# A change to a kernel

A Trainium2 kernel in raw Bass. Each change is traced through the code before it is run; then its result is given, and at the end why.

## The inputs

From the reference program:

~~~python
kernel_name = 'mk_sandwich_d1_jaxref_r2_701821'
_drawn_inputs = setup_inputs
def setup_inputs(seed: int=0):
    np.random.seed(seed)
    _w = jnp.asarray
    def _L0_attn_setup():
        import jax, jax.numpy as jnp
        import numpy as np
        B, S, H, NH = (8, 2048, 512, 16)
        HD = H // NH
        EPS_ATTN = 1e-06
        EPS_LN = 1e-12
        key = jax.random.key(seed)
        ks = jax.random.split(key, 10)
        s = 1.0 / np.sqrt(H)
        return {'input_tensor': jax.random.normal(ks[0], (B, S, H), dtype=jnp.float32), 'attention_mask': jnp.zeros((B, S), dtype=jnp.int32), 'Wq': jax.random.normal(ks[1], (H, H), dtype=jnp.float32) * s, 'bq': jnp.zeros((H,), dtype=jnp.float32), 'Wk': jax.random.normal(ks[2], (H, H), dtype=jnp.float32) * s, 'bk': jnp.zeros((H,), dtype=jnp.float32), 'Wv': jax.random.normal(ks[3], (H, H), dtype=jnp.float32) * s, 'bv': jnp.zeros((H,), dtype=jnp.float32), 'Wd': jax.random.normal(ks[4], (H, H), dtype=jnp.float32) * s, 'bd': jnp.zeros((H,), dtype=jnp.float32), 'gamma': jnp.ones((H,), dtype=jnp.float32), 'beta': jnp.zeros((H,), dtype=jnp.float32)}
    _L0_attn_in = _L0_attn_setup()
    def _L0_ffn_setup():
        import jax, jax.numpy as jnp
        import numpy as np
        B, N, D = (4, 1024, 512)
        SPARSITY = 0.01
        key = jax.random.key(seed)
        k1, k2, k3 = jax.random.split(key, 3)
        x = jax.random.normal(k1, (B, N, D), dtype=jnp.float32)
        spatial = jax.random.normal(k2, (D, D), dtype=jnp.float32) * 0.02
        freq = jnp.fft.fft(spatial, axis=-1)
        k = int(D * SPARSITY)
        mag = jnp.abs(freq)
        kth = jax.lax.top_k(mag, k)[0][:, -1:]
        w_sparse = jnp.where(mag >= kth, freq, 0.0 + 0j)
        bias = jax.random.normal(k3, (D,), dtype=jnp.float32) * 0.01
        return {'x': x, 'w_freq_real': jnp.real(w_sparse).astype(jnp.float32), 'w_freq_imag': jnp.imag(w_sparse).astype(jnp.float32), 'bias': bias}
    _L0_ffn_in = _L0_ffn_setup()
    _d = {'L0_attn_input_tensor': _L0_attn_in['input_tensor'], 'L0_attn_attention_mask': _L0_attn_in['attention_mask'], 'L0_attn_Wq': _L0_attn_in['Wq'], 'L0_attn_bq': _L0_attn_in['bq'], 'L0_attn_Wk': _L0_attn_in['Wk'], 'L0_attn_bk': _L0_attn_in['bk'], 'L0_attn_Wv': _L0_attn_in['Wv'], 'L0_attn_bv': _L0_attn_in['bv'], 'L0_attn_Wd': _L0_attn_in['Wd'], 'L0_attn_bd': _L0_attn_in['bd'], 'L0_attn_gamma': _L0_attn_in['gamma'], 'L0_attn_beta': _L0_attn_in['beta'], 'L0_ffn_w_freq_real': _L0_ffn_in['w_freq_real'], 'L0_ffn_w_freq_imag': _L0_ffn_in['w_freq_imag'], 'L0_ffn_bias': _L0_ffn_in['bias']}
    _x0 = _d['L0_attn_input_tensor']
    _d['L0_attn_input_tensor'] = jax.random.normal(jax.random.fold_in(jax.random.key(seed), 1), (8, 2048, 512), dtype=_x0.dtype)
    del _x0
    return _d
def setup_inputs(seed=0):
    import zlib
    import numpy as np
    out = dict(_drawn_inputs(seed))
    spreads = {'L0_attn_bq': (0.0, 2.0),
     'L0_attn_bk': (0.0, 2.0),
     'L0_attn_bv': (0.0, 0.1),
     'L0_attn_bd': (0.0, 0.1),
     'L0_attn_gamma': (1.0, 0.2),
     'L0_attn_beta': (0.0, 0.1)}
    factors = {'L0_attn_Wq': 8.0, 'L0_attn_Wk': 8.0, 'L0_attn_Wv': 4.908, 'L0_ffn_bias': 21.837}
    for name, (base, spread) in spreads.items():
        noise = np.random.default_rng([zlib.crc32(name.encode()), seed]).standard_normal(out[name].shape)
        drawn = base * np.exp(spread * noise) if base else spread * noise
        out[name] = jnp.asarray(drawn.astype(out[name].dtype))
    for name, factor in factors.items():
        out[name] = (out[name] * factor).astype(out[name].dtype)
    return out
~~~

## The kernel

This version passes the check below. Parts that the changes do not touch are left out, as marked.

~~~python
from contextlib import ExitStack
import concourse.bass as bass
from concourse import mybir
P = 128
TPG = 4
F32 = mybir.dt.float32
F32R = mybir.dt.float32r
I32 = mybir.dt.int32
U32 = mybir.dt.uint32
ALU = mybir.AluOpType
ACT = mybir.ActivationFunctionType
EPS_LN = 1e-5
EPS_INNER = 1e-12
EPS_ATTN = 1e-6
RSQRT_MAGIC = 1597463007
NEWTON = 3
def ticks(i, c):
    return c * 4 + (i - 3)
def two_back(i, c):
    return c * 4 - 4 if i < 2 else c * 4 + (i - 5)
def steps(b, i, c):
    return c * 4 + (i - 3) + b * 3
def back(i, c, n):
    return (i - n, c) if i >= n else (i - n + TPG, c - 1)
def wait(eng, sem, count):
    if isinstance(count, int) and count <= 0:
        return
    eng.wait_ge(sem, count + 1)
def wait_apart(eng, sem, value, settled, least):
    eng.wait_ge(settled, least)
    eng.wait_ge(sem, value + 1)
def build(nc, x, wq, wk, wv, wd, bq, bk, bv, bd, gamma, beta, wr, wi, fbias, dft, consts, spread_f, out):
    ROWS, D = x.shape
    C = D // P
    B = 8
    NG = ROWS // (B * P * TPG)
    NH = 16
    GR = TPG * P
    assert C == 4 and NG == 4 and D == 512 and GR == 512
    with ExitStack() as ctx:
        def sb(name, shape, dt=F32):
            return ctx.enter_context(nc.sbuf_tensor(name, shape, dt))
        def sem(name):
            return ctx.enter_context(nc.semaphore(name))
        def sems(name):
            return [sem(f"{name}{i}") for i in range(TPG)]
# ... lines 47 to 107 left out
        banks = [ctx.enter_context(nc.psum_tensor(f"bank{i}", [P, D], F32)) for i in range(8)]
# ... lines 109 to 114 left out
        def setup_sems(names):
            return [sem(n) for n in names.split()]
        def made_by(names):
            return [sem(n) for n in names.split()]
# ... lines 119 to 138 left out
        def start(eng, made):
            for one in made:
                eng.sem_inc(one, 1)
        chunked = lambda a: a.rearrange("(c p) n -> p c n", p=P)
        block = ctx.enter_context(nc.Block())
        @block.sync
        def _(sp):
            start(sp, by_sp)
            def load_xa(i, c, first_row):
                wait(sp, x1f_ok[i], c - 1)
                sp.dma_start(xa[:, i, :], x[bass.ds(first_row + i * P, P), :]).then_inc(xa_in[i], 16)
            def load_xb(i, c, first_row):
                wait(sp, x2_ok[i], c - 1)
                sp.dma_start(xb[:, i, :], x[bass.ds(first_row + i * P, P), :]).then_inc(xb_in[i], 16)
            def store(i, c, first_row):
                wait(sp, fin_ok, ticks(i, c))
                sp.dma_start(out[bass.ds(first_row + i * P, P), :], x2[:, i, :]).then_inc(out_st[i], 16)
# ... lines 156 to 173 left out
            def batch(b, last):
# ... lines 175 to 177 left out
                for g in range(NG):
                    wrapped = last and g == NG - 1
                    for i in range(TPG):
                        load_xa(i, b * NG + (g + 2), 0 if wrapped else row + (g + 1) * GR)
                for k in range(NG * TPG + TPG):
                    g, i = divmod(k, TPG)
# ... lines 184 to 193 left out
        def _(pool):
# ... lines 195 to 198 left out
            def x1lo(i, c):
                wait(pool, x1hi_ok, ticks(i, c))
                pool.tensor_tensor(x1_lo[i], x1f[:, i, :], x1_hi[i], ALU.subtract).then_inc(x1lo_ok[i], 1)
            def kacc(i, c, b):
                wait(pool, k_ok, ticks(i, c))
                wait(pool, kacc_zero, b + 1)
                if i:
                    wait(pool, kacc_ok, ticks(i - 1, c))
                else:
                    wait(pool, kacc_ok, c * 4 - 4)
                pool.tensor_tensor(k_acc[:], k_acc[:], k_f[:, i % 2, :], ALU.add).then_inc(kacc_ok, 1)
            def affine(i, c):
                wait(pool, n_ok, ticks(i, c))
                pool.tensor_tensor(h[:, i % 2, :], h[:, i % 2, :], gamma_bc[:], ALU.mult).then_inc(gam_ok, 1)
                wait(pool, gam_ok, ticks(i, c))
                pool.tensor_tensor(h[:, i % 2, :], h[:, i % 2, :], beta_bc[:], ALU.add).then_inc(gb_ok, 1)
            def q_low(i, c, g):
                wait(pool, qhi_ok, ticks(i, c))
                s = slice(i * P, (i + 1) * P)
                pool.tensor_tensor(act_T[:, 1, :, s], q_T[:, :, bass.ds(g * GR + i * P, P)], act_T[:, 0, :, s],
                                   ALU.subtract).then_inc(qlo_ok, 1)
# ... lines 220 to 246 left out
        def _(act):
            start(act, by_act)
            def copy(dst, src):
                return act.activation(dst, src, ACT.Copy)
            def make_x1f(i, c):
                wait(act, ln1_ok, c)
                wait(act, x1t_ps[i], c - 1)
                wait(act, x1lo_ok[i], c - 1)
                act.activation(x1f[:, i, :], xa[:, i, :], ACT.Identity, bias=nm1[:, i:i + 1], scale=r1[:, i:i + 1]).then_inc(x1f_ok[i], 1)
            def xt_hi(i, c):
                wait(act, x1t_ps[i], c)
                wait(act, k_ps[i], c - 1)
                copy(act_T[:, 0, :, i * P:(i + 1) * P], t_ps[i % 2][:].rearrange("p (c n) -> p c n", c=C)).then_inc(xthi, 1)
            def exp_q(u, c):
                wait(act, q_ps, ticks(u, c))
                wait(act, q_ok, two_back(u, c))
                act.activation(e_q[:, u % 2, :], mm_ps[u % 2][:], ACT.Relu, bias=nbq_col[:, u:u + 1], scale=-1.0).then_inc(rq_ok, 1)
                wait(act, rq_ok, ticks(u, c))
                act.activation(e_q[:, u % 2, :], e_q[:, u % 2, :], ACT.Exp, scale=-1.0).then_inc(eq_ok, 1)
            def split_x1(i, c, b):
                wait(act, kx_done, c * 4 - 4)
                wait(act, y_ps, b * (NG * TPG))
                wait(act, x1f_ok[i], c)
                copy(x1_hi[i], x1f[:, i, :]).then_inc(x1hi_ok, 1)
            def exp_k(i, c):
                wait(act, k1_ok, ticks(i, c))
                wait(act, k_ok, two_back(i, c))
                act.activation(e_k[:, i % 2, :], k1[:, i % 2, :], ACT.Relu, bias=eps_col[:, 2:3], scale=-1.0).then_inc(rk_ok, 1)
                wait(act, rk_ok, ticks(i, c))
                act.activation(e_k[:, i % 2, :], e_k[:, i % 2, :], ACT.Exp, scale=-1.0).then_inc(ek_ok, 1)
            def split_k(i, c):
                wait(act, k_ok, ticks(i, c))
                wait(act, kx_done, two_back(i, c))
                copy(k_hi[:, i % 2, :], k_f[:, i % 2, :]).then_inc(khi_ok, 1)
            def copy_den(c):
                wait(act, d_ps, c)
                wait(act, dt_ps, c - 1)
                copy(den_sb, den_ps[0:NH, :]).then_inc(den_ok, 1)
            def z_hi(c):
                wait(act, zt_ps, c)
                wait(act, zb_done, c * 4 - 4)
                copy(z_hl[:, 0, :], den_ps[0:NH, :]).then_inc(zhi_ok, 1)
            def q_hi(i, c, g, before):
                wait(act, qp_ok, c * 4)
                wait(act, hs_done, before)
                copy(act_T[:, 0, :, i * P:(i + 1) * P], q_T[:, :, bass.ds(g * GR + i * P, P)]).then_inc(qhi_ok, 1)
            def root(j, i, c):
                wait(act, mv_ok[j], ticks(i, c))
                eps = 0 if j else 1
                act.activation(sd[:, j:j + 1], mv[:, j, 1:2], ACT.Sqrt, bias=eps_col[:, eps:eps + 1]).then_inc(sd_ok[j], 1)
            def normalise(j, dst, src, done):
                act.activation(dst, src, ACT.Identity, bias=nm[:, j:j + 1], scale=rs[:, j:j + 1]).then_inc(done, 1)
            def make_n(i):
                normalise(0, h[:, i % 2, :], h[:, i % 2, :], n_ok)
            def make_u(i):
                normalise(1, h[:, i % 2, :], h[:, i % 2, :], u_ok)
            def make_x3(i, c):
                wait(act, x3t_ps, two_back(i, c))
                normalise(2, x3[:, i % 2, :], x2[:, i, :], x3_ok)
            def x3_hi(i, c):
                wait(act, x3t_ps, ticks(i, c))
                wait(act, y_ps, two_back(i, c))
                copy(x3_T[:, i % 2, 0, :, :], t_ps[i % 2][:].rearrange("p (c n) -> p c n", c=C)).then_inc(x3hi, 1)
            def y_root(i, c):
                wait(act, y_ps, ticks(i, c))
                act.activation(junk, mm_ps[i % 2][:], ACT.Square, accum_out=ssq[:, i % 2:i % 2 + 1]).then_inc(ysq_ok, 1)
                wait(act, ysq_ok, ticks(i, c))
                act.activation(sd_y[:, i % 2:i % 2 + 1], ssq[:, i % 2:i % 2 + 1], ACT.Sqrt, bias=eps_col[:, 0:1], scale=1.0 / D).then_inc(sdy_ok, 1)
            act.wait_ge(pre, 3)
            for n, w in enumerate((w_qT, w_kT)):
                act.wait_ge(w_in3, 16 * (n + 1))
                copy(w[:, 0], x1f[:]).then_inc(split_hi, 1)
            for n in range(C):
                act.wait_ge(m1_ps, 2 * n + 1)
                copy(p_T[:, n, :], banks[0 + 2 * (n % 2)][:]).then_inc(m1_act, 1)
            for n in range(C):
                act.wait_ge(m2_c, n + 1)
                copy(w_m[:, 0, n, :], work[:, 4 + n, :]).then_inc(m2_hi, 1)
            act.wait_ge(setup_done, 1)
            for i in range(TPG):
                make_x1f(i, 1)
            for i in range(TPG):
                xt_hi(i, 1)
            def phase1(c, b, more):
                exp_q(0, c)
                exp_q(1, c)
                split_x1(0, c, b)
                split_x1(1, c, b)
                exp_q(2, c)
                split_x1(2, c, b)
                split_x1(3, c, b)
                exp_q(3, c)
                make_x1f(0, c + 1)
                make_x1f(1, c + 1)
                for i in range(TPG):
                    exp_k(i, c)
                    if i < 2:
                        make_x1f(i + 2, c + 1)
                    if more:
                        xt_hi(i, c + 1)
                    split_k(i, c)
            def slot(i, c, b, prev, coming=None, den=None, z=None):
                one, two, three, four = (back(i, c, n) if prev or i >= n else None for n in (1, 2, 3, 4))
                if coming is not None:
                    q_hi(*coming)
                if den is not None:
                    copy_den(den)
                if two:
                    root(2, *two)
                if three:
                    x3_hi(*three)
                root(0, i, c)
                if one:
                    root(1, *one)
                wait(act, nm_ok, steps(b, i, c))
                make_n(i)
                if z is not None:
                    z_hi(z)
                if four:
                    y_root(*four)
                if one:
                    make_u(one[0])
                if two:
                    make_x3(*two)
            def phase2(c, b, g, prev, more):
                done = c * 4 - 4
                slot(0, c, b, prev, (1, c, g, done), c + 1 if more else None)
                slot(1, c, b, prev, (2, c, g, done), None, c + 1 if more else None)
                slot(2, c, b, prev, (3, c, g, done))
                slot(3, c, b, prev, (0, c + 1, g + 1, c * 4 - 3) if more else None)
            def phase2_end(c, b):
                root(2, 2, c)
                x3_hi(1, c)
                wait(act, nm_ok, steps(b, 0, c + 1))
                make_x3(2, c)
                y_root(0, c)
                x3_hi(2, c)
                y_root(1, c)
                root(1, 3, c)
                wait(act, nm_ok, steps(b, 1, c + 1))
                make_u(3)
                xt_hi(0, c + 1)
                xt_hi(1, c + 1)
                root(2, 3, c)
                wait(act, nm_ok, steps(b, 2, c + 1))
                make_x3(3, c)
                y_root(2, c)
                x3_hi(3, c)
                xt_hi(2, c + 1)
                xt_hi(3, c + 1)
                y_root(3, c)
            with act.Fori(0, B) as b:
                with act.Fori(0, NG - 1) as g:
                    phase1(act.snap(b * NG + g + 1), b, True)
                c3 = act.snap(b * NG + NG)
                phase1(c3, b, False)
                wait(act, kx_done, c3 * 4)
                for j in (0, 2):
                    copy(kx_T[:, j, :], kx_ps[j][:]).then_inc(kx_act, 1)
                c0 = act.snap(b * NG + 1)
                copy_den(c0)
                z_hi(c0)
                for u in range(C):
                    wait(act, kvw_ps, b * C + (u + 1))
                    copy(kvw[:, 0, u, :], banks[u][:]).then_inc(kvwhi, 1)
                q_hi(0, c0, 0, c0 * 4 - 4)
                phase2(c0, b, 0, False, True)
                with act.Fori(1, NG - 1) as g:
                    phase2(act.snap(b * NG + g + 1), b, g, True, True)
                c3 = act.snap(b * NG + NG)
                phase2(c3, b, NG - 1, True, False)
                phase2_end(c3, b)
        @block.vector
        def _(dve):
            start(dve, by_dve)
            dve.wait_ge(w_in2, 16 * 8)
            dve.tensor_scalar(bk1_bc[:], bk1_bc[:], 1.0, None, ALU.add)
            dve.tensor_scalar(bq1_col[:], bq_col[:], 1.0, None, ALU.add)
            dve.tensor_scalar(nbq_col[:], bq_col[:], -1.0, None, ALU.mult)
            dve.wait_ge(w_in, 16 * 6)
            dve.tensor_tensor(cols[:, 0:1], ident[:, 0:1], ident[:, 1:2], ALU.add)
            dve.tensor_tensor(cols[:, 1:2], ident[:, 2:3], ident[:, 3:4], ALU.add).then_inc(cols_ok, 1)
            dve.wait_ge(cols_ok, 1)
            for n in range(2):
                dve.tensor_scalar(pick[:, n, :], ones, cols[:, n:n + 1], None, ALU.mult)
            dve.tensor_copy(spread[:], den_sb.rearrange("h (u n) -> h u n", u=C))
            for n, w in enumerate((w_qT, w_kT)):
                dve.wait_ge(split_hi, n + 1)
                dve.tensor_tensor(w[:, 1], x1f[:], w[:, 0], ALU.subtract).then_inc(split_done, 1)
            for n in range(C):
                dve.wait_ge(m1_ps, 2 * n + 2)
                dve.tensor_copy(r_T[:, n, :], banks[1 + 2 * (n % 2)][:]).then_inc(m1_dve, 1)
            setup_steps = [0]
            def link(ins):
                setup_steps[0] += 1
                ins.then_inc(m2_out, 1)
                dve.wait_ge(m2_out, setup_steps[0])
            def centre(dst, src, scale):
                link(dve.bn_stats(bn[:, 0, :], src))
                link(dve.bn_aggr(mv[:, 0, :], bn[:, 0, :]))
                return dve.tensor_scalar(dst, src, mv[:, 0, 0:1], scale, ALU.subtract, ALU.mult)
            for n in range(C):
                dve.wait_ge(m2_ps, n + 1)
                centre(work[:, 4 + n, :], banks[4 + n % 2][:], 1.0 / D).then_inc(m2_c, 1)
                dve.wait_ge(m2_hi, n + 1)
                link(dve.tensor_tensor(w_m[:, 1, n, :], work[:, 4 + n, :], w_m[:, 0, n, :], ALU.subtract))
            fb, bd_b, acc, hi_f = x1f[:, 0, :], x1f[:, 1, :], x1f[:, 2, :], x1f[:, 3, :]
            dve.wait_ge(w_in3, 16 * 4)
            link(centre(fb, fb, 1.0))
            link(dve.memset(acc, 0.0))
            for n, bias in enumerate((fb, bd_b)):
                link(dve.tensor_copy(bias_rows[:], bias))
                link(dve.tensor_copy(hi_f, bias_rows[:]))
                link(dve.tensor_tensor(bias, bias, hi_f, ALU.subtract))
                for part, row in ((hi_f, 2 * n), (bias, 2 * n + 1)):
                    link(dve.scalar_tensor_tensor(out=acc, in0=part, scalar=ident[:, row:row + 1], in1=acc, op0=ALU.mult, op1=ALU.add))
            dve.tensor_copy(bias_rows[:], acc).then_inc(setup_done, 1)
            def ln1_stats(i, c):
                dve.wait_ge(xa_in[i], c * 16)
                dve.bn_stats(stats[:, i, :], xa[:, i, :]).then_inc(ln1_bn, 1)
            LN1_STEPS = 2 + 3 * NEWTON + 2
            def ln1_finish(c, g=None):
                n = [0]
                def step(ins):
                    n[0] += 1
                    ins.then_inc(dve_ln1, 1)
                    dve.wait_ge(dve_ln1, (c - 1) * LN1_STEPS + n[0])
                dve.wait_ge(ln1_bn, c * 4)
                if g is not None:
                    dve.tensor_copy(r1_all[:, bass.ds(g * TPG, TPG)], r1[:])
                for i in range(TPG):
                    ins = dve.bn_aggr(mv1[:, i, :], stats[:, i, :])
                step(ins)
                v, y, a = nr[:, 0, :], nr[:, 1, :], nr[:, 2, :]
                step(dve.tensor_scalar(v, mv1[:, :, 1], EPS_LN, None, ALU.add))
                step(dve.tensor_scalar(a.bitcast(U32), v.bitcast(U32), 1, None, ALU.logical_shift_right))
                wait(dve, x1f_ok[3], c - 1)
                step(dve.tensor_scalar(y.bitcast(I32), a.bitcast(I32), -1, RSQRT_MAGIC, ALU.mult, ALU.add))
                for s in range(NEWTON):
                    step(dve.scalar_tensor_tensor(out=a, in0=y, scalar=-0.5, in1=v, op0=ALU.mult, op1=ALU.mult))
                    step(dve.tensor_tensor(a, a, y, ALU.mult))
                    last = s == NEWTON - 1
                    step(dve.scalar_tensor_tensor(out=r1[:] if last else y, in0=a, scalar=1.5, in1=y, op0=ALU.add, op1=ALU.mult))
                assert n[0] == LN1_STEPS
                dve.scalar_tensor_tensor(out=nm1[:], in0=mv1[:, :, 0], scalar=-1.0, in1=r1[:], op0=ALU.mult,
                                         op1=ALU.mult).then_inc(ln1_ok, 1)
            def xt_lo(i, c):
                wait(dve, xthi, ticks(i, c))
                s = slice(i * P, (i + 1) * P)
                dve.tensor_tensor(act_T[:, 1, :, s], t_ps[i % 2][:].rearrange("p (c n) -> p c n", c=C),
                                  act_T[:, 0, :, s], ALU.subtract).then_inc(xtlo, 1)
            def q_feature(u, c, g):
                wait(dve, eq_ok, ticks(u, c))
                dve.scalar_tensor_tensor(out=q_T[:, u, bass.ds(g * GR, GR)], in0=mm_ps[u % 2][:], scalar=bq1_col[:, u:u + 1],
                                         in1=e_q[:, u % 2, :], op0=ALU.add, op1=ALU.max).then_inc(q_ok, 1)
            def k_bias(i, c):
                wait(dve, k_ps[i], c)
                wait(dve, ek_ok, two_back(i, c))
                dve.tensor_tensor(k1[:, i % 2, :], mm_ps[i % 2][:], bk1_bc[:], ALU.add).then_inc(k1_ok, 1)
            def k_feature(i, c):
                wait(dve, ek_ok, ticks(i, c))
                wait(dve, kacc_ok, two_back(i, c))
                wait(dve, khi_ok, two_back(i, c))
                dve.tensor_tensor(k_f[:, i % 2, :], e_k[:, i % 2, :], k1[:, i % 2, :], ALU.max).then_inc(k_ok, 1)
            def k_low(i, c):
                wait(dve, khi_ok, ticks(i, c))
                dve.tensor_tensor(k_lo[:, i % 2, :], k_f[:, i % 2, :], k_hi[:, i % 2, :], ALU.subtract).then_inc(klo_ok, 1)
            def phase1(c, g, more):
                for i in range(TPG):
                    ln1_stats(i, c + 1)
                q_feature(0, c, g)
                ln1_finish(c + 1, g)
                for u in range(1, C):
                    q_feature(u, c, g)
                k_bias(0, c)
                for i in range(TPG):
                    k_feature(i, c)
                    if more:
                        xt_lo(i, c + 1)
                    if i + 1 < TPG:
                        k_bias(i + 1, c)
                    k_low(i, c)
            def invert(c):
                wait(dve, dt_ps, c)
                wait(dve, zt_ps, c - 1)
                dve.reciprocal(z_row[:, :, 0:NH], zrow_ps[:, 0:TPG * NH].rearrange("p (t h) -> p t h", h=NH)).then_inc(z_ok, 1)
            def z_low(c):
                wait(dve, zhi_ok, c)
                dve.tensor_tensor(z_hl[:, 1, :], den_ps[0:NH, :], z_hl[:, 0, :], ALU.subtract).then_inc(zlo_ok, 1)
            def q_scaled(u, c, g):
                wait(dve, zb_done, ticks(u, c))
                rows = bass.ds(g * GR, GR)
                dve.tensor_tensor(q_T[:, u, rows], zb_ps[u % 2][:], q_T[:, u, rows], ALU.mult).then_inc(qp_ok, 1)
            def residual(i, c):
                wait(dve, hs_done, ticks(i, c))
                dve.wait_ge(xb_in[i], c * 16)
                wait(dve, r1g_ok, c)
                dve.scalar_tensor_tensor(out=h[:, i % 2, :], in0=xb[:, i, :], scalar=r1_g[:, i:i + 1], in1=hs_ps[i % 2][:],
                                         op0=ALU.mult, op1=ALU.add).then_inc(h_ok, 1)
            def stats_of(j, src):
                dve.bn_stats(bn[:, j, :], src).then_inc(bn_ok[j], 1)
            def moments(j, i, c):
                wait_apart(dve, bn_ok[j], ticks(i, c), pre, 3)
                dve.bn_aggr(mv[:, j, :], bn[:, j, :]).then_inc(mv_ok[j], 1)
            def scales(first, end, root_of, tile, step):
                wait(dve, sd_ok[root_of], tile)
                dve.reciprocal(rs[:, first:end], sd[:, first:end]).then_inc(rs_ok, 1)
                wait(dve, rs_ok, step)
                dve.scalar_tensor_tensor(out=nm[:, first:end], in0=mv[:, first:end, 0], scalar=-1.0, in1=rs[:, first:end],
                                         op0=ALU.mult, op1=ALU.mult).then_inc(nm_ok, 1)
            def add_x(i, c):
                wait(dve, u_ok, ticks(i, c))
                wait(dve, out_st[i], c * 16 - 16)
                dve.tensor_tensor(x2[:, i, :], xb[:, i, :], h[:, i % 2, :], ALU.add).then_inc(x2_ok[i], 1)
            def x3_low(i, c):
                wait(dve, x3hi, ticks(i, c))
                dve.tensor_tensor(x3_T[:, i % 2, 1, :, :], t_ps[i % 2][:].rearrange("p (c n) -> p c n", c=C),
                                  x3_T[:, i % 2, 0, :, :], ALU.subtract).then_inc(x3lo, 1)
            def finish(i, c):
                wait(dve, sdy_ok, ticks(i, c))
                dve.reciprocal(rs_y[:, i % 2:i % 2 + 1], sd_y[:, i % 2:i % 2 + 1]).then_inc(rsy_ok, 1)
                wait(dve, rsy_ok, ticks(i, c))
                dve.scalar_tensor_tensor(out=x2[:, i, :], in0=mm_ps[i % 2][:], scalar=rs_y[:, i % 2:i % 2 + 1],
                                         in1=x2[:, i, :], op0=ALU.mult, op1=ALU.add).then_inc(fin_ok, 1)
            def stats_u(i, c):
                wait(dve, gb_ok, ticks(i, c))
                stats_of(1, h[:, i % 2, :])
            def stats_x2(i, c):
                wait(dve, x2_ok[i], c)
                stats_of(2, x2[:, i, :])
            def slot(i, c, b, prev, z=None):
                one, two, three, four = (back(i, c, n) if prev or i >= n else None for n in (1, 2, 3, 4))
                if two:
                    wait(dve, x2_ok[two[0]], two[1])
                residual(i, c)
                if two:
                    stats_of(2, x2[:, two[0], :])
                wait(dve, h_ok, ticks(i, c))
                stats_of(0, h[:, i % 2, :])
                if two:
                    moments(2, *two)
                if one:
                    stats_u(*one)
                moments(0, i, c)
                if three:
                    x3_low(*three)
                if one:
                    moments(1, *one)
                    scales(0, 3 if two else 2, 1, ticks(*one), steps(b, i, c))
                else:
                    scales(0, 1, 0, ticks(i, c), steps(b, i, c))
                if z is not None:
                    z_low(z)
                if four:
                    finish(*four)
                if one:
                    add_x(*one)
            def phase2(c, b, g, prev, more):
                dve.tensor_copy(r1_g[:], r1_all[:, bass.ds(g * TPG, TPG)]).then_inc(r1g_ok, 1)
                slot(0, c, b, prev)
                if more:
                    invert(c + 1)
                slot(1, c, b, prev, c + 1 if more else None)
                if more:
                    q_scaled(0, c + 1, g + 1)
                    q_scaled(1, c + 1, g + 1)
                slot(2, c, b, prev)
                if more:
                    q_scaled(2, c + 1, g + 1)
                    q_scaled(3, c + 1, g + 1)
                slot(3, c, b, prev)
            def phase2_end(c, b):
                stats_x2(2, c)
                moments(2, 2, c)
                x3_low(1, c)
                scales(2, 3, 2, ticks(2, c), steps(b, 0, c + 1))
                finish(0, c)
                x3_low(2, c)
                finish(1, c)
                stats_u(3, c)
                moments(1, 3, c)
                scales(1, 2, 1, ticks(3, c), steps(b, 1, c + 1))
                xt_lo(0, c + 1)
                add_x(3, c)
                stats_x2(3, c)
                moments(2, 3, c)
                xt_lo(1, c + 1)
                scales(2, 3, 2, ticks(3, c), steps(b, 2, c + 1))
                finish(2, c)
                x3_low(3, c)
                xt_lo(2, c + 1)
                xt_lo(3, c + 1)
                finish(3, c)
            for i in range(TPG):
                ln1_stats(i, 1)
            ln1_finish(1)
            for i in range(TPG):
                xt_lo(i, 1)
            with dve.Fori(0, B) as b:
                with dve.Fori(0, NG - 1) as g:
                    phase1(dve.snap(b * NG + g + 1), g, True)
                c3 = dve.snap(b * NG + NG)
                phase1(c3, NG - 1, False)
                wait(dve, kx_done, c3 * 4)
                for j in (1, 3):
                    dve.tensor_copy(kx_T[:, j, :], kx_ps[j][:]).then_inc(kx_dve, 1)
                mask4 = head_mask.unsqueeze(1).broadcast_to([P, C, P])
                wait(dve, ksum_ps, b + 1)
                dve.scalar_tensor_tensor(out=ksum_h[:], in0=t_ps[1][:, 0:C * NH].rearrange("p (u h) -> p u h", h=NH), scalar=EPS_ATTN,
                                         in1=own_head, op0=ALU.add, op1=ALU.mult).then_inc(ksum_ok, 1)
                c0 = dve.snap(b * NG + 1)
                invert(c0)
                z_low(c0)
                for u in range(C):
                    q_scaled(u, c0, 0)
                wait(dve, kv_ps, b + 1)
                dve.tensor_tensor(kv_T[:], t_ps[0][:].rearrange("p (c n) -> p c n", c=C), mask4, ALU.mult).then_inc(kv_ok, 1)
                for u in range(C):
                    wait(dve, kvwhi, b * C + (u + 1))
                    dve.tensor_tensor(kvw[:, 1, u, :], banks[u][:], kvw[:, 0, u, :], ALU.subtract).then_inc(kvwlo, 1)
                phase2(c0, b, 0, False, True)
                with dve.Fori(1, NG - 1) as g:
                    phase2(dve.snap(b * NG + g + 1), b, g, True, True)
                c3 = dve.snap(b * NG + NG)
                phase2(c3, b, NG - 1, True, False)
                phase2_end(c3, b)
        @block.tensor
        def _(pe):
            start(pe, by_pe)
            def split_product(dst, left_hi, left_lo, right_hi, right_lo, start, stop, **kw):
                pe.matmul(dst, left_hi, right_hi, start=start, stop=False, **kw)
                pe.matmul(dst, left_hi, right_lo, start=False, stop=False, **kw)
                return pe.matmul(dst, left_lo, right_hi, start=False, stop=stop, **kw)
            pe.wait_ge(w_in, 16 * 6)
            for n in range(C):
                o = slice(n * P, (n + 1) * P)
                if n >= 2:
                    pe.wait_ge(m1_act, n - 1)
                    pe.wait_ge(m1_dve, n - 1)
                for bank, right_r, right_i in ((banks[2 * (n % 2)], cosm, sinm), (banks[2 * (n % 2) + 1], sinm, ncos)):
                    for j in range(C):
                        pe.matmul(bank[:], wr_sb[:, j, o], right_r[:, j, :], start=(j == 0), stop=False)
                        mm = pe.matmul(bank[:], wi_sb[:, j, o], right_i[:, j, :], start=False, stop=(j == C - 1))
                    mm.then_inc(m1_ps, 1)
            pe.wait_ge(m1_act, C)
            pe.wait_ge(m1_dve, C)
            for n in range(C):
                o = slice(n * P, (n + 1) * P)
                if n >= 2:
                    pe.wait_ge(m2_c, n - 1)
                for j in range(C):
                    pe.matmul(banks[4 + n % 2][:], p_T[:, j, o], cosm[:, j, :], start=(j == 0), stop=False)
                    mm = pe.matmul(banks[4 + n % 2][:], r_T[:, j, o], sinm[:, j, :], start=False, stop=(j == C - 1))
                mm.then_inc(m2_ps, 1)
            def transpose_x1(i, c):
                wait(pe, x1f_ok[i], c)
                wait(pe, xtlo, two_back(i, c))
                for j in range(C):
                    mm = pe.transpose(t_ps[i % 2][:, j * P:(j + 1) * P], x1f[:, i, j * P:(j + 1) * P], ident)
                mm.then_inc(x1t_ps[i], 1)
            def project_q(u, c, b):
                wait(pe, xtlo, c * 4)
                if u < 2:
                    wait(pe, k1_ok, c * 4 - 4)
                    wait(pe, fin_ok, b * (NG * TPG))
                else:
                    wait(pe, q_ok, ticks(u - 2, c))
                for j in range(C):
                    o = slice(u * P, (u + 1) * P)
                    mm = split_product(mm_ps[u % 2][:], w_qT[:, 0, j, o], w_qT[:, 1, j, o], act_T[:, 0, j, :], act_T[:, 1, j, :],
                                       j == 0, j == C - 1)
                mm.then_inc(q_ps, 1)
            def project_k(i, c):
                if i < 2:
                    wait(pe, q_ok, ticks(i + 2, c))
                else:
                    wait(pe, k1_ok, ticks(i - 2, c))
                for j in range(C):
                    s = slice(i * P, (i + 1) * P)
                    mm = split_product(mm_ps[i % 2][:], act_T[:, 0, j, s], act_T[:, 1, j, s], w_kT[:, 0, j, :], w_kT[:, 1, j, :],
                                       j == 0, j == C - 1)
                mm.then_inc(k_ps[i], 1)
            def outer_kx(i, c, first):
                wait(pe, x1lo_ok[i], c)
                wait(pe, klo_ok, ticks(i, c))
                for j in range(C):
                    o = slice(j * P, (j + 1) * P)
                    mm = split_product(kx_ps[j][:], x1_hi[i][:, o], x1_lo[i][:, o], k_hi[:, i % 2, :], k_lo[:, i % 2, :],
                                       first, False, skip_group_check=True)
                mm.then_inc(kx_done, 1)
            def phase1(c, b, first, more):
                project_q(0, c, b)
                if not first:
                    outer_kx(2, c - 1, False)
                project_q(1, c, b)
                if not first:
                    outer_kx(3, c - 1, False)
                project_q(2, c, b)
                project_q(3, c, b)
                project_k(0, c)
                if more:
                    transpose_x1(0, c + 1)
                project_k(1, c)
                if more:
                    transpose_x1(1, c + 1)
                project_k(2, c)
                if more:
                    transpose_x1(2, c + 1)
                outer_kx(0, c, first)
                project_k(3, c)
                if more:
                    transpose_x1(3, c + 1)
                outer_kx(1, c, False)
            def denominators(c, g):
                wait(pe, qp_ok, c * 4 - 4)
                for u in range(C):
                    mm = pe.matmul(den_ps[0:NH, :], ksum_h[:, u, :], q_T[:, u, bass.ds(g * GR, GR)], start=(u == 0), stop=(u == C - 1))
                mm.then_inc(d_ps, 1)
            def turn_denominators(c):
                wait(pe, den_ok, c)
                pe.matmul(zrow_ps[:, 0:NH], ident, ones[:, 0:NH], start=True, stop=True)
                for t in range(TPG):
                    mm = pe.transpose(zrow_ps[:, t * NH:(t + 1) * NH], den_sb[:, t * P:(t + 1) * P], ident[0:NH, 0:NH])
                mm.then_inc(dt_ps, 1)
            def turn_back(c):
                wait(pe, z_ok, c)
                for t in range(TPG):
                    mm = pe.transpose(den_ps[:, t * P:(t + 1) * P], z_row[:, t, :], ident)
                mm.then_inc(zt_ps, 1)
            def spread_z(u, c):
                wait(pe, zlo_ok, c)
                if u >= 2:
                    wait(pe, qp_ok, ticks(u - 2, c))
                pe.matmul(zb_ps[u % 2][:], spread[:, u, :], z_hl[:, 0, :], start=True, stop=False)
                pe.matmul(zb_ps[u % 2][:], spread[:, u, :], z_hl[:, 1, :], start=False, stop=True).then_inc(zb_done, 1)
            def attention(i, c):
                wait(pe, qlo_ok, ticks(i, c))
                wait(pe, h_ok, two_back(i, c))
                pe.matmul(hs_ps[i % 2][:], pick[:, 1, :], bias_rows[:], start=True, stop=False)
                for u in range(C):
                    s = slice(i * P, (i + 1) * P)
                    mm = split_product(hs_ps[i % 2][:], act_T[:, 0, u, s], act_T[:, 1, u, s], kvw[:, 0, u, :], kvw[:, 1, u, :],
                                       False, u == C - 1)
                mm.then_inc(hs_done, 1)
            def transpose_x3(i, c):
                wait(pe, x3_ok, ticks(i, c))
                wait(pe, x3lo, two_back(i, c))
                for j in range(C):
                    mm = pe.transpose(t_ps[i % 2][:, j * P:(j + 1) * P], x3[:, i % 2, j * P:(j + 1) * P], ident)
                mm.then_inc(x3t_ps, 1)
            def ffn(i, c):
                wait(pe, x3lo, ticks(i, c))
                wait(pe, fin_ok, two_back(i, c))
                pe.matmul(mm_ps[i % 2][:], pick[:, 0, :], bias_rows[:], start=True, stop=False)
                for j in range(C):
                    mm = split_product(mm_ps[i % 2][:], x3_T[:, i % 2, 0, j, :], x3_T[:, i % 2, 1, j, :], w_m[:, 0, j, :], w_m[:, 1, j, :],
                                       False, j == C - 1)
                mm.then_inc(y_ps, 1)
            def phase2(c, g, prev, more):
                if more:
                    denominators(c + 1, g + 1)
                for i in range(TPG):
                    attention(i, c)
                    if more and i == 0:
                        turn_denominators(c + 1)
                    if more and i == 1:
                        turn_back(c + 1)
                    if more and i == 2:
                        spread_z(2, c + 1)
                        spread_z(3, c + 1)
                    if prev or i == 3:
                        transpose_x3(*back(i, c, 3))
                    if prev:
                        ffn(i, c - 1)
                    if more and i == 1:
                        spread_z(0, c + 1)
                        spread_z(1, c + 1)
            def phase2_end(c):
                transpose_x3(1, c)
                ffn(0, c)
                transpose_x3(2, c)
                ffn(1, c)
                wait(pe, x3lo, c * 4 - 1)
                transpose_x1(0, c + 1)
                ffn(2, c)
                transpose_x1(1, c + 1)
                wait(pe, xtlo, c * 4 + 2)
                transpose_x3(3, c)
                transpose_x1(2, c + 1)
                wait(pe, x3lo, c * 4)
                transpose_x1(3, c + 1)
                ffn(3, c)
            pe.wait_ge(setup_done, 1)
            for i in range(TPG):
                transpose_x1(i, 1)
            with pe.Fori(0, B) as b:
                wait(pe, h_ok, b * (NG * TPG))
                wait(pe, qp_ok, b * (NG * TPG))
                phase1(pe.snap(b * NG + 1), b, True, True)
                with pe.Fori(1, NG - 1) as g:
                    phase1(pe.snap(b * NG + g + 1), b, False, True)
                c3 = pe.snap(b * NG + NG)
                phase1(c3, b, False, False)
                outer_kx(2, c3, False)
                outer_kx(3, c3, False)
                wait(pe, kacc_ok, c3 * 4)
                wait(pe, xtlo, c3 * 4)
                for u in range(C):
                    mm = pe.matmul(t_ps[1][:, u * NH:(u + 1) * NH], k_acc[:, u * P:(u + 1) * P], ones[:, 0:NH], start=True, stop=True)
                mm.then_inc(ksum_ps, 1)
                wait(pe, kx_act, b * 2 + 2)
                wait(pe, kx_dve, b * 2 + 2)
                wait(pe, ksum_ok, b + 1)
                c0 = pe.snap(b * NG + 1)
                denominators(c0, 0)
                turn_denominators(c0)
                for u in range(C):
                    if u == 1:
                        turn_back(c0)
                    if u == 3:
                        spread_z(0, c0)
                        spread_z(1, c0)
                    o = slice(u * P, (u + 1) * P)
                    for j in range(C):
                        pe.matmul(t_ps[0][:, o], w_vT[:, j, o], kx_T[:, j, o], start=(j == 0), stop=False)
                    mm = pe.matmul(t_ps[0][:, o], bv_bc[:, o], k_acc[:, o], start=False, stop=True)
                mm.then_inc(kv_ps, 1)
                spread_z(2, c0)
                spread_z(3, c0)
                wait(pe, kv_ok, b + 1)
                wait(pe, qp_ok, c0 * 4)
                for u in range(C):
                    pe.matmul(banks[u][:], kv_T[:, u, :], w_dT[:, u, :], start=True, stop=True).then_inc(kvw_ps, 1)
                wait(pe, kvwlo, b * C + C)
                phase2(c0, 0, False, True)
                with pe.Fori(1, NG - 1) as g:
                    phase2(pe.snap(b * NG + g + 1), g, True, True)
                c3 = pe.snap(b * NG + NG)
                phase2(c3, NG - 1, True, False)
                phase2_end(c3)
def constants():
    import numpy as np
    d = 512
    jk = np.outer(np.arange(d), np.arange(d)) % d
    cos, sin = np.cos(2 * np.pi * jk / d), np.sin(2 * np.pi * jk / d)
    dft = np.stack([cos, sin, -cos]).astype(np.float32)
    own = (np.arange(d) // 32)[:, None] == np.arange(16)[None, :]
    head = np.arange(P) // 32
    consts = np.concatenate([np.eye(P), head[:, None] == head[None, :], np.ones((P, P)),
                             own.reshape(4, P, 16).transpose(1, 0, 2).reshape(P, 64)], axis=1).astype(np.float32)
    return dft, np.ascontiguousarray(consts), np.ascontiguousarray(own.T.astype(np.float32))
def kernel(**inputs):
    import numpy as np
    import concourse.bacc as bacc
    from concourse.bass_utils import run_bass_kernel_spmd
    a = {k[3:]: np.asarray(v) for k, v in inputs.items()}
    x = np.ascontiguousarray(a["attn_input_tensor"]).reshape(-1, 512)
    dft, consts, spread_f = constants()
# ... lines 905 to 913 left out
    aps = {n: nc.dram_tensor(f"{n}_dram", v.shape, F32, kind="ExternalInput").ap() for n, v in arrays.items()}
    out = nc.dram_tensor("out_dram", x.shape, F32, kind="ExternalOutput").ap()
# ... lines 916 to 919 left out
~~~

## The check

Each version is built for the chip and then run in the instruction-level simulator with its race detector on. The run must end, and the outputs must be finite and agree with the reference within bounds. A version can fail by a data race, a semaphore race, a deadlock, NaN or inf, wrong values, a read of memory that it has not written, or a refusal by the build. The simulator fills memory that was never written with NaN and refuses most reads of bytes that still belong to an earlier tile.

## Change 1, to the kernel above

~~~diff
--- before.py
+++ after.py
@@ -373,7 +373,9 @@
                 slot(0, c, b, prev, (1, c, g, done), c + 1 if more else None)
                 slot(1, c, b, prev, (2, c, g, done), None, c + 1 if more else None)
                 slot(2, c, b, prev, (3, c, g, done))
-                slot(3, c, b, prev, (0, c + 1, g + 1, c * 4 - 3) if more else None)
+                slot(3, c, b, prev)
+                if more:
+                    q_hi(0, c + 1, g + 1, c * 4 - 3)
             def phase2_end(c, b):
                 root(2, 2, c)
                 x3_hi(1, c)
@@ -574,58 +576,55 @@
             def stats_x2(i, c):
                 wait(dve, x2_ok[i], c)
                 stats_of(2, x2[:, i, :])
-            def slot(i, c, b, prev, z=None):
+            def slot(i, c, b, prev, z=None, scaled=()):
                 one, two, three, four = (back(i, c, n) if prev or i >= n else None for n in (1, 2, 3, 4))
                 if two:
+                    add_x(*two)
                     wait(dve, x2_ok[two[0]], two[1])
                 residual(i, c)
                 if two:
                     stats_of(2, x2[:, two[0], :])
                 wait(dve, h_ok, ticks(i, c))
                 stats_of(0, h[:, i % 2, :])
+                if one:
+                    stats_u(*one)
                 if two:
                     moments(2, *two)
+                moments(0, i, c)
                 if one:
-                    stats_u(*one)
-                moments(0, i, c)
+                    moments(1, *one)
                 if three:
                     x3_low(*three)
                 if one:
-                    moments(1, *one)
                     scales(0, 3 if two else 2, 1, ticks(*one), steps(b, i, c))
                 else:
                     scales(0, 1, 0, ticks(i, c), steps(b, i, c))
                 if z is not None:
                     z_low(z)
+                for q in scaled:
+                    q_scaled(*q)
                 if four:
                     finish(*four)
-                if one:
-                    add_x(*one)
             def phase2(c, b, g, prev, more):
                 dve.tensor_copy(r1_g[:], r1_all[:, bass.ds(g * TPG, TPG)]).then_inc(r1g_ok, 1)
                 slot(0, c, b, prev)
                 if more:
                     invert(c + 1)
                 slot(1, c, b, prev, c + 1 if more else None)
-                if more:
-                    q_scaled(0, c + 1, g + 1)
-                    q_scaled(1, c + 1, g + 1)
-                slot(2, c, b, prev)
-                if more:
-                    q_scaled(2, c + 1, g + 1)
-                    q_scaled(3, c + 1, g + 1)
-                slot(3, c, b, prev)
+                slot(2, c, b, prev, None, [(u, c + 1, g + 1) for u in (0, 1)] if more else ())
+                slot(3, c, b, prev, None, [(u, c + 1, g + 1) for u in (2, 3)] if more else ())
             def phase2_end(c, b):
+                add_x(2, c)
                 stats_x2(2, c)
                 moments(2, 2, c)
                 x3_low(1, c)
                 scales(2, 3, 2, ticks(2, c), steps(b, 0, c + 1))
                 finish(0, c)
                 x3_low(2, c)
-                finish(1, c)
                 stats_u(3, c)
                 moments(1, 3, c)
                 scales(1, 2, 1, ticks(3, c), steps(b, 1, c + 1))
+                finish(1, c)
                 xt_lo(0, c + 1)
                 add_x(3, c)
                 stats_x2(3, c)
@@ -811,7 +810,7 @@
                         turn_denominators(c + 1)
                     if more and i == 1:
                         turn_back(c + 1)
-                    if more and i == 2:
+                    if more and i == 3:
                         spread_z(2, c + 1)
                         spread_z(3, c + 1)
                     if prev or i == 3:
~~~

### Trace

1. Hunks, in order.
 - ACT `phase2`: `q_hi(0, c + 1, g + 1, c * 4 - 3)` moves from the head of slot 3 to behind it; touches `act_T`, `q_T`, `qp_ok`, `hs_done`, `qhi_ok`.
 - DVE `slot`: `add_x` moves from the end, for `one`, to the head, for `two`; touches `x2`, `xb`, `h`, `u_ok`, `out_st`, `x2_ok`.
 - DVE `slot`: `stats_u` goes before `moments(2)`, and `moments(1)` before `x3_low`; touches `bn`, `mv`, `x3_T`.
 - DVE: `q_scaled` moves inside slots 2 and 3, behind `scales`; touches `zb_ps`, `q_T`, `qp_ok`.
 - DVE `phase2_end`: `add_x(2, c)` is added first; `finish(1, c)` goes behind the second `scales`.
 - PE: `spread_z(2)` and `spread_z(3)` move from i == 2 to i == 3; touches `zb_ps`, `zb_done`.

2. Counts of `add_x`. With `prev` False, slot 2 has two=0 and slot 3 has two=1. The next chunk has two=(2,c-1) in slot 0, two=(3,c-1) in slot 1, then 0 and 1. The last chunk ends with tile 1; `phase2_end` adds 2 and later 3. Each tile comes once, in order. For c=1, x2_ok[0] goes from 1 (the start increment) to 2, which meets `wait(..., 1)`.

3. Does the late `add_x` race with `residual`? In slot 2, `add_x(0,c)` reads `h[:, 0, :]` and `residual(2,c)` writes the same bytes, now one right behind the other on DVE. Between them stands `wait(dve, x2_ok[two[0]], two[1])`, which needs the completion increment of exactly that `add_x`. It also orders `stats_of(2, ...)` behind the write of `x2`. The Trainium skill's VectorE page says that the pipeline drain alone does not make a same-engine read-after-write safe; the semaphore does. Closed by that line.

4. Is `x2` free when `add_x` writes it? `finish(i,c-1)` runs in slot i of c, `add_x(i,c)` two slots later. For tile 2 these are slot 2 of c and slot 0 of c+1. `wait(dve, out_st[i], c * 16 - 16)` waits for the store of c-1, which follows `fin_ok` at `ticks(i, c-1)`. ACT's `make_x3` reads the tile after `root(2)`, whose `mv_ok[2]` comes after `x2_ok`. Closed.

5. Can SP deadlock? The order in `batch` is left out. With tiles numbered k, `load_xb(k)` needs `add_x(k-4)`, now at the head of slot k-2, formerly at the end of slot k-3; `residual(k)` needs it in slot k. `add_x(k)` needs store(k-4), whose finish is in slot k, before slot k+2. The printed dependences run forwards. The unseen interleaving is not judged.

6. Statistics. `stats_u` writes `bn[:, 1]`, `moments(2)` reads `bn[:, 2]`, each through its own `bn_ok[j]`. Can `moments(1)` overwrite `mv[:, 1]` while ACT still reads it? The previous slot's `scales` waited for `sd_ok[1]`, raised by that reader. Does `scales` read a fresh `mv`? It waits for `sd_ok[1]` at `ticks(*one)`, which is behind `mv_ok[1]`; `root(2)` and `root(0)` precede `root(1)` on ACT, which the skill's PSUM page calls a strict FIFO. The first slot uses `sd_ok[0]` instead. Closed.

7. Does the earlier `stats_u` block anything? `moments(2,two)` now waits for `gb_ok(one)`. Pool's `affine(one)` needs `n_ok(one)`, made by ACT in the preceding slot. ACT's `root(2,two)` comes later, so it is not a source of that increment. The hanging case would be Pool issuing `q_low(0,c+1)` before `affine(2,c)`: `q_low` would need `q_hi` behind ACT slot 3, which needs DVE slot 3, which needs `gb_ok(2)`. Pool's order is left out. ACT issues `make_n(2)` before `q_hi(0,c+1)` in the old text too, so nothing printed asks for that order. With `q_low(0,c+1)` only before `affine(3,c)` there is no cycle, because slot 3 needs `gb_ok(2)` and not `gb_ok(3)`.

8. The cycle of `spread_z` and `q_scaled`, taken at c=1 with c+1=2.
 - PE i=1 ends with `spread_z(0)` and `spread_z(1)`, behind `zlo_ok` from DVE slot 1; zb_done reaches 6 completed.
 - DVE slot 2 runs `scales`, then `q_scaled(0,2)` (zb_done 5) and `q_scaled(1,2)` (6); qp_ok reaches 6.
 - PE i=2 runs `attention(2)` without spreads, so DVE slot 2's residual is served earlier. PE i=3 runs `attention(3)`, then `spread_z(2)` waiting for qp_ok 5 and `spread_z(3)` for 6; both come from slot 2.
 - Then `transpose_x3(0,1)` lets ACT's `x3_hi(0)` in slot 3 run, then `root(0)` and `root(1)`, and DVE `scales`; `q_scaled(2,2)` waits for 7 and `q_scaled(3,2)` for 8, both already issued.
 Does slot 2 need anything of PE i=3? With `prev` True its `x3_low(3,c-1)` needs PE i=2's transpose. No. No cycle.

9. The moved `q_hi`. It waits for `qp_ok` at (c+1)*4, met by slot 3's `q_scaled(3)`. DVE slot 3 before that needs ACT's `root(1,2)` and, from slot 2, `make_u(1)`, all earlier on ACT. The following `finish(3,c-1)` needs `y_root` in ACT slot 3, also earlier. `attention(0,c+1)` then gets `qlo_ok`; PE's `denominators(c+2)` before it needs the same complete `qp_ok`. `hs_done` at 4c-3 frees the first 128 columns of `act_T`. `q_hi` order stays 0, 1, 2, 3. Closed.

10. PSUM. The bank map is left out, so sharing of `den_ps` or `zrow_ps` with `zb_ps` is possible. If shared: `spread_z` waits for `zlo_ok`, after `z_low` read `den_ps`, and that chain includes `z_ok`, after `invert` read `zrow_ps`. The next writer, `denominators`, waits for all four `qp_ok`. Between spreads, `qp_ok` at `ticks(u - 2, c)` proves the bank was read. If the bank were one of `hs_ps`, the old neighbour `attention(2)` would meet it as well; the printed waits give no further evidence. `z_hl` is protected by `zb_done` at c*4-4 in `z_hi`.

11. `phase2_end`. `add_x(2,c)` needs `u_ok(2)`, from ACT slot 3. ACT reaches `root(1,3)` only after `y_root(1)`, which needs PE `ffn(1)`; that waits for `x3lo(1)` and `fin_ok` of (3,c-1), not for `finish(1,c)`. So `scales(1,2)` completes, and `finish(1)` follows with `sdy_ok` already due. `ffn(3)` waits for fin_ok at ticks(1), which still comes before `xt_lo(0,c+1)`. PE's `transpose_x1(0,c+1)` sits before `ffn(2)` and needs no later finish. The `fin_ok` order 0, 1, 2, 3 holds. `rs`/`nm` column 1 is rewritten after `sd_ok[1]` of tile 3, behind `make_u(2)` on ACT.

12. Operands and engines are unchanged; the tuples carry (u, c+1, g+1) in the order of `q_scaled`'s parameters.

13. Weighing: no fault appears in the printed lines. The riskiest new access is `add_x(two)` reading `h` directly before `residual` overwrites it, closed by the `x2_ok` wait. What remains is SP's unseen interleaving, Pool's unseen order and the bank map. The forecast is a pass.

Verdict before the run: it passes the check (chance of passing: 87 in 100).

### Result

The version passed the check.

## Why change 1 passed

A near version deadlocked:

~~~text
DeadlockException: Deadlock detected!
simulate(): machine quiescent with 13 timeline(s) still parked — deadlock:
  Core 0: ACT waits for PE, PE waits for DVE, DVE waits for ACT.
  The program has branches, so an instruction said to be still to come may never run.
  Core 0: ACT is stuck at I-1180 (EventSemaphore, just before kernel.py:250): x3t_ps (Sem203) is 4 and must be >= 5. PE I-3523 (Matmult, kernel.py:794) adds 1 on each pass of its loop, and PE is stuck in that loop at I-3696; 11 more instructions would add to it.
[cut]
~~~

From that version to this one:

~~~diff
--- before.py
+++ after.py
@@ -811,5 +811,5 @@
                     if more and i == 1:
                         turn_back(c + 1)
-                    if more and i == 2:
+                    if more and i == 3:
                         spread_z(2, c + 1)
                         spread_z(3, c + 1)
~~~

The change puts `q_scaled(0)` and `q_scaled(1)` behind `x3_low` and `scales` in DVE slot 2. `spread_z(2, c + 1)` waits for the first of them through `qp_ok`. What keeps this free of a cycle is `if more and i == 3:` on PE, because PE's step i == 2 then issues `transpose_x3(3, c - 1)` without waiting for slot 2.

With `i == 2` the near version closes a ring at c = 2:
- PE holds in `spread_z(2, 3)`, ahead of `transpose_x3(3, 1)`.
- ACT slot 2 holds in `x3_hi(3, 1)`, whose `wait(act, x3t_ps, ticks(i, c))` asks for 4 + 1 = 5. The semaphore stands at 4: the start increment plus tiles 0, 1 and 2.
- DVE slot 2 likely holds in `x3_low(3, 1)`, waiting for `x3hi`, with `q_scaled(0, 3)` behind it.

The message prints 4 and 5 and the ring ACT, PE, DVE, ACT. Its printed part does not name the waits of PE and DVE. Chunk c = 1 escapes because `prev` is False and slot 2 has no `three`.

In the passing version slot 2 needs nothing that stands behind PE's i == 3 spreads, so it can raise `qp_ok` and end their waits. The rule comes from the code: each engine's stream is in order, so a wait must not stand ahead of an instruction that its own producer needs.

The trace in hindsight. The forecast was right. Step 8 decided it: slot 2's `x3_low(3,c-1)` "needs PE i=2's transpose", which stands before the spreads at i == 3; that is exactly the edge that closes the near version's ring. Its numbers recount correctly: `qp_ok` 5 and 6 for the two spreads, `zb_done` 7 and 8 for the last `q_scaled` calls. One clause of step 8 is false: the missing spreads at i == 2 do not serve slot 2's residual earlier, because `attention(2)` stands ahead of them in the old text too. Its finding of no cycle does not rest on that clause. Steps 5, 7 and 10 left SP's `batch`, Pool's order and the bank map open; the pass settles them for the simulated run, and nothing about a chip. Step 8 did not run the `i == 2` placement, so it did not say what the PE hunk prevents.

To carry over. When work on one engine moves behind waits inside a slot, check each other engine that waits for it: that wait must stand after everything the slot still needs from that engine before it reaches the moved work. Run a trip with `prev` True, since the first trip can lack the edge.
